# A change to a kernel

A Trainium2 kernel in Tile for eight cores. Each change is traced through the code before it is run; then its result is given, and at the end why.

## The inputs

From the reference program:

~~~python
kernel_name = 'mk_prb_d1_jaxref_r8_1e1753'
~~~

The reference program's inputs, by name, type and shape, before any split over the cores:

~~~text
L0_attn_X: bfloat16 [2, 2048, 128]
L0_attn_Wq: bfloat16 [4, 128, 128]
L0_attn_Wk: bfloat16 [4, 128, 128]
L0_attn_Wv: bfloat16 [4, 128, 128]
L0_attn_Wg: bfloat16 [4, 128, 128]
L0_attn_Wo: bfloat16 [4, 128, 128]
L0_attn_W1: bfloat16 [4, 128, 256]
L0_attn_W2: bfloat16 [4, 256, 128]
L0_attn_ln_scale: bfloat16 [128]
L0_attn_ln_bias: bfloat16 [128]
L0_attn_gn_scale: bfloat16 [4, 128]
L0_attn_gn_bias: bfloat16 [4, 128]
L0_ffn_wg: bfloat16 [128, 8]
L0_ffn_W1: bfloat16 [8, 128, 512]
L0_ffn_b1: bfloat16 [8, 512]
L0_ffn_W2: bfloat16 [8, 512, 128]
L0_ffn_b2: bfloat16 [8, 128]
~~~

## The kernel

This version passes the check below. Parts that the changes do not touch are left out, as marked.

~~~python
import numpy as np
import ml_dtypes
from concourse import mybir
import concourse.bass as bass
F32 = mybir.dt.float32
F16 = mybir.dt.float16
I32 = mybir.dt.int32
BF = mybir.dt.bfloat16
ALU = mybir.AluOpType
ACT = mybir.ActivationFunctionType
AX = mybir.AxisListType
L, D, F, H, DH = 4, 128, 256, 8, 16
E, FE = 8, 512
EPS = 1e-5
CAP = int(4096 / 8 * 1.25) + 1
SLOTS = 128
NB, U = 4, 2
NU = NB // U
MAGIC = float(0x5F3759DF)
def input_shard_spec():
    return {"L0_attn_X": ("core_a", ("core_b", "hbm"), None)}
def _tables():
# ... lines 23 to 71 left out
def kernel(tc, ins, outs):
# ... lines 73 to 80 left out
    I = {k[3:]: v for k, v in ins.items()}
    V, A, P, T, S = nc.vector, nc.scalar, nc.gpsimd, nc.tensor, nc.sync
    grp = [list(range(8))]
    with tc.sbuf_pool(name="const", bufs=1) as cp, tc.sbuf_pool(name="work", bufs=2) as wp, \
            tc.psum_pool(name="px", bufs=1) as px, tc.psum_pool(name="pw", bufs=3) as pw, \
            tc.psum_pool(name="pm", bufs=1) as pmo:
        def bank(dt=F32):
            return pw.tile([128, 512 if dt == F32 else 1024], dt, tag="w", name="w")
        def mbank(dt=F32):
            return pmo.tile([128, 512 if dt == F32 else 1024], dt, tag="m", name="m")
        def mm(o, lhsT, rhs, start, stop=True):
            return T.matmul(o, lhsT=lhsT, rhs=rhs, start=start, stop=stop, skip_group_check=True)
        x = cp.tile([128, NB, D], BF, name="x")
        S.dma_start(out=x[:], in_=I["attn_X"][0].rearrange("(j p) d -> p j d", p=128))
        cb = cp.tile([128, 5, 128], BF, name="cb")
        vecb = cp.tile([128, 2 + 2 * L], BF, name="vecb")
        wqkv = cp.tile([128, L, 384], BF, name="wqkv")
        wg = cp.tile([128, L, D], BF, name="wg")
        wo = cp.tile([128, L, D], BF, name="wo")
        w1 = cp.tile([128, L, F], BF, name="w1")
        w2 = cp.tile([128, L, 2, D], BF, name="w2")
        rot = cp.tile([128, 2, 2, NB, 128], BF, name="rot")
        cf = cp.tile([128, 80], F32, name="cf")
        wgm = cp.tile([128, E], BF, name="wgm")
        sel = cp.tile([8, E, 128], BF, name="sel")
        b1r = cp.tile([E, FE], BF, name="b1r")
        b2r = cp.tile([E, D], BF, name="b2r")
        w1m = cp.tile([128, E, FE], BF, name="w1m")
        w2m = cp.tile([128, E, 4, D], BF, name="w2m")
        pid = S.partition_id()
        def ld(eng, dst, src):
            eng.dma_start(out=dst, in_=src)
        def ld_l(eng, dst, name, ls):
            eng.dma_start(out=dst, in_=I["attn_" + name][ls].rearrange("l d f -> d l f"))
        dw = cp.tile([128, 8, 128], BF, name="dw")
# ... lines 116 to 140 left out
        def late_loads():
            ld(A, sel[:], sel_d[:, :, :])
            ld(A, b1r[:], I["ffn_b1"][:, :])
            ld(A, b2r[:], I["ffn_b2"][:, :])
            for g in range(2):
                es = slice(4 * g, 4 * g + 4)
                ld(A, w1m[:, es], I["ffn_W1"][es].rearrange("e d f -> d e f"))
            for g in range(2):
                es = slice(4 * g, 4 * g + 4)
                ld(A, w2m[:, es], I["ffn_W2"][es].rearrange("e (c p) d -> p e c d", c=4))
        ident, tri, bdm, ones, perm = (cb[:, i] for i in range(5))
        wtab, prior, par, keyc, pcol, e128 = (cf[:, a:b] for a, b in ((0, 8), (8, 16), (16, 18), (18, 26), (26, 34), (34, 42)))
        par32 = cf[:, 48:80]
        class Filler:
            def __init__(self, gen):
                self.gen, self.open, self.done, self.held = gen, set(), set(), None
            def step(self):
                if self.held is not None:
                    if self.held not in self.open:
                        return False
                    self.held = None
                try:
                    m = next(self.gen)
                except StopIteration:
                    self.gen = iter(())
                    self.done.add("end")
                    return False
                if m:
                    k, v = m
                    if k == "gate" and v not in self.open:
                        self.held = v
                    elif k == "done":
                        self.done.add(v)
                return True
            def drain(self, mark):
                while mark not in self.done:
                    assert self.step() or mark in self.done, mark
        def run(gens, pace=1):
            gens = list(gens)
            while gens:
                for g in list(gens):
                    try:
                        next(g)
                    except StopIteration:
                        gens.remove(g)
                for _ in range(pace):
                    fill.step()
        nhalf = cp.tile([128, NB], F32, name="nhalf")
        zz = cp.tile([128, 256], BF, name="zz")
        warm = cp.tile([128, 1], F32, name="warm")
        st = cp.tile([128, NB, 6], F32, name="st0")
        mv = cp.tile([128, NB, 2], F32, name="mv0")
        ve = cp.tile([128, NB], F32, name="ve0")
        r0 = cp.tile([128, NB], F32, name="r0")
        v01 = cp.tile([128, NB], F32, name="v01")
        r01 = cp.tile([128, NB], F32, name="r01")
        xh0 = cp.tile([128, NB, D], BF, name="xh0")
        vec = cp.tile([128, 2 + 2 * L], F32, name="vec")
        lns, lnb = vec[:, 0:1], vec[:, 1:2]
        iota_i = cp.tile([128, E * SLOTS], I32, name="iota_i")
        iota = cp.tile([128, E * SLOTS], F16, name="iota")
        wv = wqkv[:, :, 256:384].rearrange("p l (h v) -> p l h v", h=H)
        vm = cp.tile([128, L, H], F32, name="vm")
        wos = cp.tile([128, L, 2, D], BF, name="wos")
        wsum = cp.tile([128, L, 2], F32, name="wsum")
        wrow = cp.tile([128, L, 4], BF, name="wrow")
        w2s = cp.tile([128, L, 2], F32, name="w2s")
        wot = cp.tile([128, L, 2, D], F32, name="wot")
        xn = cp.tile([128, NB, D], BF, name="xn")
        base = cp.tile([128, NB, D], F32, name="base")
        mean = [cp.tile([128, U], F32, name=f"mean{u}") for u in range(NU)]
        xt = [px.tile([128, U, D], F32, name=f"xres{u}") for u in range(NU)]
        xres = [t[:] for t in xt]
        bb = [px.tile([128, 512], F32, name=f"bb{u}") for u in range(NU)]
        keep = {}
        W = U * 128
        G = U * H
        def prep_v(l):
            V.tensor_reduce(vm[:, l], wv[:, l], axis=AX.X, op=ALU.add)
            yield
            V.tensor_scalar(vm[:, l], vm[:, l], 1.0 / DH, None, ALU.mult)
            yield
            V.tensor_tensor(wv[:, l], wv[:, l], vm[:, l].unsqueeze(2).to_broadcast([128, H, DH]), ALU.subtract)
            yield
        def prep_o(l):
            for k in range(2):
                A.activation(wot[:, l, k], wo[:, l], ACT.Copy, scale=vec[:, 2 + k * L + l:3 + k * L + l], accum_out=wsum[:, l, k:k + 1])
                yield
            if l < L - 1:
                for k in range(2):
                    wj = wp.tile([128, D], BF, name="wj")
                    A.activation(wj[:], w2[:, l, k], ACT.Copy, accum_out=w2s[:, l, k:k + 1])
                    yield
            V.tensor_scalar(wsum[:, l], wsum[:, l], 1.0 / D, None, ALU.mult)
            yield
            V.tensor_tensor(wos[:, l], wot[:, l], wsum[:, l].unsqueeze(2).to_broadcast([128, 2, D]), ALU.subtract)
            yield
            V.tensor_copy(wrow[:, l, 0:2], wsum[:, l])
            yield
            if l < L - 1:
                V.tensor_scalar(w2s[:, l], w2s[:, l], 1.0 / D, None, ALU.mult)
                yield
                V.tensor_tensor(w2[:, l], w2[:, l], w2s[:, l].unsqueeze(2).to_broadcast([128, 2, D]), ALU.subtract)
                yield
                V.tensor_copy(wrow[:, l, 2:4], w2s[:, l])
                yield
        def rms_steps(u, k):
            X = xres[u]
            ss = wp.tile([128, 3], F32, name="ss", bufs=4)
            s6 = wp.tile([128, 6], F32, name="s6", bufs=4)
            sj = wp.tile([128, D], BF, name="sj")
            A.activation(sj[:], X[:, 1], ACT.Square, scale=float(D) ** -0.5, accum_out=ss[:, 2:3])
            V.bn_stats(s6[:], X[:, 0])
            yield
            V.bn_aggr(ss[:, 0:2], s6[:])
            yield
            v1 = wp.tile([128, U], F32, name="v1", bufs=4)
            V.tensor_scalar(v1[:], ss[:, 1:3], EPS, None, ALU.add)
            yield
            rr = wp.tile([128, U], F32, name="rr", bufs=4)
            P.tensor_tensor(rr[:], v1[:], nhalf[:, 0:U], ALU.pow)
            yield
            xh = wp.tile([128, U, D], BF, name="xh", bufs=3)
            V.tensor_tensor(xh[:], X, rr[:].unsqueeze(2).to_broadcast([128, U, D]), ALU.mult)
            k["xh"] = xh
            yield
        def transposed_steps(u, k, xh, tp):
            tb = tp.bitcast(BF)
            for i in range(U):
                T.transpose(tb[:, 128 * i:128 * i + 128], xh[:, i], ident)
            yield
            t = wp.tile([128, W], BF, name="lnT", bufs=4)
            if u == 0:
                A.activation(t[:], tb[:, 0:W], ACT.Identity, bias=lnb, scale=lns)
            else:
                V.tensor_scalar(t[:], tb[:, 0:W], lns, lnb, ALU.mult, ALU.add)
            k["lnT"] = t
            yield
        def rotate(eng, i, u, qkv):
            js = slice(U * u, U * u + U)
            ra = wp.tile([128, U, 128], BF, name=f"ra{i}", bufs=3)
            rb = wp.tile([128, U, 128], BF, name=f"rb{i}", bufs=3)
            src = qkv[:, :, 128 * i:128 * i + 128]
            eng.tensor_tensor(ra[:], src, rot[:, i, 0, js], ALU.mult)
            eng.tensor_tensor(rb[:].rearrange("p j (a s) -> p (j a) s", s=2), src.rearrange("p j (a s) -> p j a s", s=2)[:, :, :, ::-1],
                              rot[:, i, 1, js].rearrange("p j (a s) -> p (j a) s", s=2), ALU.mult)
            return ra, rb
        def a1_first(l, u):
            k = keep[l, u] = {}
            if l == 0:
                xh = xh0[:, U * u:U * u + U]
            else:
                yield from rms_steps(u, k)
                xh = k["xh"]
            k["tq"] = bank()
            yield from transposed_steps(u, k, xh, k["tq"][:, 256:384])
            kv = bb[u][:].rearrange("p (j f) -> p j f", j=U)
            k["kv"], k["ln"] = kv, k["lnT"]
            for i in range(U):
                mm(kv[:, i], k["lnT"][:, 128 * i:128 * i + 128], wqkv[:, l, 128:384], True)
            k["qkv"] = wp.tile([128, U, 384], BF, name="qkv", bufs=4)
            yield
        def a1_rest(l):
            ks = [keep[l, u] for u in range(NU)]
            sp = keep[l, "sp"] = bank()
            for u, k in enumerate(ks):
                for i in range(U):
                    mm(k["tq"][:, 128 * i:128 * i + 128], k["ln"][:, 128 * i:128 * i + 128], wqkv[:, l, 0:128], True)
            for u, k in enumerate(ks):
                A.activation(k["qkv"][:, :, 128:256], k["kv"][:, :, 0:128], ACT.Copy)
                k["rk"] = rotate(V, 1, u, k["qkv"])
            yield
            for u, k in enumerate(ks):
                A.activation(k["qkv"][:, :, 256:384], k["kv"][:, :, 128:256], ACT.Copy)
                for g in range(4):
                    rows = slice(32 * g, 32 * g + 32)
                    for i in range(U):
                        for a in range(2):
                            mm(sp[rows, 384:416], k["rk"][a][:, i, rows], k["qkv"][:, i, 256 + 32 * g:288 + 32 * g],
                               u == 0 and i == 0 and a == 0, u == NU - 1 and i == U - 1 and a == 1)
            se_ = wp.tile([128, 32], BF, name="se_")
            V.tensor_tensor(se_[:], sp[:, 384:416], par32, ALU.mult)
            keep[l, "se"] = se_
            yield
        def a2(l):
            ks = [keep[l, u] for u in range(NU)]
            sp = keep[l, "sp"]
            for u in (1, 0):
                A.activation(ks[u]["qkv"][:, :, 0:128], ks[u]["tq"][:, 0:W].rearrange("p (j f) -> p j f", j=U), ACT.Copy)
            ks[1]["rq"] = rotate(V, 0, 1, ks[1]["qkv"])
            ks[0]["rq"] = rotate(P, 0, 0, ks[0]["qkv"])
            yield
            for u in range(NU):
                k = ks[u]
                k["qT"] = wp.tile([128, W], BF, name="qT", bufs=3)
                k["kT"] = wp.tile([128, 2, W], BF, name="kT", bufs=3)
                for i in range(U):
                    for a in range(2):
                        mm(bb[u][:, W + 128 * i:W + 128 * i + 128], k["rk"][a][:, i], ident, a == 0, a == 1)
                A.activation(k["kT"][:, 0], bb[u][:, W:2 * W], ACT.Copy, scale=par[:, 0:1])
                V.tensor_scalar(k["kT"][:, 1], bb[u][:, W:2 * W], par[:, 1:2], None, ALU.mult)
                yield
            for b in range(NB - 1):
                for i in range(b + 1):
                    kk = ks[i // U]
                    for a in range(2):
                        mm(sp[:, 128 * b:128 * b + 128], kk["rk"][a][:, i % U], kk["qkv"][:, i % U, 256:384], i == 0 and a == 0, i == b and a == 1)
            for u in (1, 0):
                k = ks[u]
                for i in range(U):
                    for a in range(2):
                        mm(bb[u][:, 128 * i:128 * i + 128], k["rq"][a][:, i], ident, a == 0, a == 1)
                A.activation(k["qT"][:], bb[u][:, 0:W], ACT.Copy)
                if u == 1:
                    sm = keep[l, "sm"] = wp.tile([128, NB - 1, 128], BF, name="sm", bufs=2)
                    V.tensor_tensor(sm[:], sp[:, 0:384].rearrange("p (b f) -> p b f", b=NB - 1), bdm.unsqueeze(1).to_broadcast([128, NB - 1, 128]), ALU.mult)
                yield
            for u in range(NU):
                k = ks[u]
                gp = bank()
                mm(gp[:, 0:W], wg[:, l], k["ln"][:], True)
                th = wp.tile([128, W], BF, name="th")
                A.activation(th[:], gp[:, 0:W], ACT.Tanh, scale=0.5)
                k["gT"] = wp.tile([128, W], BF, name="gT", bufs=4)
                V.scalar_tensor_tensor(k["gT"][:], th[:], 1.0, gp[:, 0:W], ALU.add, ALU.mult)
                yield
            todo = []
            def av(u, g, am):
                k = ks[u]
                for i in range(U):
                    for e in range(2):
                        h = 2 * g + e
                        mm(bb[u][:, 128 * i + 16 * h:128 * i + 16 * h + 16], am[:, 2 * i + e], k["qkv"][:, i, 256 + 16 * h:272 + 16 * h], k.setdefault("first", True), False)
                        k["first"] = False
            for g0 in (0, 2):
                for u in (1, 0):
                    for g in (g0, g0 + 1):
                        k = ks[u]
                        at = bank()
                        rows = slice(32 * g, 32 * g + 32)
                        for i in range(U):
                            for e in range(2):
                                c = 256 * i + 128 * e
                                mm(at[:, c:c + 128], k["kT"][rows, e, 128 * i:128 * i + 128], k["qT"][rows, 128 * i:128 * i + 128], True)
                        am = wp.tile([128, 2 * U, 128], BF, name=f"am{g}", bufs=2)
                        if g % 2 == 0:
                            V.tensor_tensor(am[:], at[:].rearrange("p (a n) -> p a n", n=128), tri.unsqueeze(1).to_broadcast([128, 2 * U, 128]), ALU.mult)
                        else:
                            ar = wp.tile([128, 2 * U, 128], BF, name=f"ar{g}", bufs=2)
                            A.activation(ar[:], at[:].rearrange("p (a n) -> p a n", n=128), ACT.Copy)
                            P.affine_select(am[:], ar[:], pattern=[[0, 2 * U], [1, 128]], compare_op=ALU.is_ge, fill=0.0, base=0, channel_multiplier=-1)
                        todo.append((u, g, am))
                        if len(todo) > 3:
                            av(*todo.pop(0))
                        yield
            for t in todo:
                av(*t)
            for u in (1, 0):
                for i in range(U):
                    j = U * u + i
                    if j:
                        mm(bb[u][:, 128 * i:128 * i + 128], ks[u]["qT"][:, 128 * i:128 * i + 128], sm[:, j - 1], False, False)
            yield
        def cross_state(l, ev):
            s0p = bank()
            for r in range(8):
                mm(s0p[:, 0:32], dw[:, r], ev[:, r], r == 0, r == 7)
            s0 = wp.tile([128, 128], BF, name="s0")
            V.tensor_tensor(s0[:].rearrange("p (g f) -> p g f", g=4), s0p[:, 0:32].unsqueeze(1).to_broadcast([128, 4, 32]), bdm.rearrange("p (g f) -> p g f", g=4), ALU.mult)
            keep[l, "s0"] = s0
            yield
        def stage_b(l, u):
            k = keep[l, u]
            y, qT, gT, s0 = bb[u], k["qT"], k["gT"], keep[l, "s0"]
            X = xres[u]
            for i in range(U):
                sl = slice(128 * i, 128 * i + 128)
                mm(y[:, sl], qT[:, sl], s0[:], False)
            yield
            sq = wp.tile([128, W], F32, name="sq")
            A.activation(sq[:], y[:, 0:W], ACT.Square)
            yield
            gv = wp.tile([128, G], F32, name="gv")
            V.tensor_reduce(gv[:], sq[:].rearrange("p (a v) -> p a v", v=DH), axis=AX.X, op=ALU.add)
            yield
            V.tensor_scalar(gv[:], gv[:], 1.0 / DH, EPS, ALU.mult, ALU.add)
            yield
            gy = wp.tile([128, G], F32, name="gy")
            gt = wp.tile([128, G], F32, name="gt")
            V.tensor_scalar(gy[:].bitcast(I32), gv[:].bitcast(I32), -0.5, MAGIC, ALU.mult, ALU.add)
            yield
            for _ in range(2):
                V.tensor_tensor(gt[:], gy[:], gy[:], ALU.mult)
                yield
                V.scalar_tensor_tensor(gt[:], gt[:], -0.5, gv[:], ALU.mult, ALU.mult)
                yield
                V.scalar_tensor_tensor(gy[:], gt[:], 1.5, gy[:], ALU.add, ALU.mult)
                yield
            yn = wp.tile([128, W], BF, name="yn")
            V.tensor_tensor(yn[:].rearrange("p (a v) -> p a v", v=DH), y[:, 0:W].rearrange("p (a v) -> p a v", v=DH), gy[:].unsqueeze(2).to_broadcast([128, G, DH]), ALU.mult)
            yield
            ytp = y[:, 256:384].bitcast(BF)
            for i in range(U):
                T.transpose(ytp[:, 128 * i:128 * i + 128], yn[:, 128 * i:128 * i + 128], ident)
            for i in range(U):
                mm(X[:, i], gT[:, 128 * i:128 * i + 128], wos[:, l, 1], False, False)
            yield
            yg = wp.tile([128, W], BF, name="yg")
            V.tensor_tensor(yg[:], ytp[:, 0:W], gT[:], ALU.mult)
            yield
            for i in range(U):
                mm(X[:, i], yg[:, 128 * i:128 * i + 128], wos[:, l, 0], False)
            yield
            if l == L - 1:
                for i in range(U):
                    sl = slice(128 * i, 128 * i + 128)
                    mm(y[:, i:i + 1], gT[:, sl], wrow[:, l, 1:2], i == 0, False)
                    mm(y[:, i:i + 1], yg[:, sl], wrow[:, l, 0:1], False)
            yield from rms_steps(u, k)
            if l == L - 1:
                V.tensor_tensor(mean[u][:], mean[u][:], y[:, 0:U], ALU.add)
                js = slice(U * u, U * u + U)
                V.tensor_tensor(base[:, js], base[:, js], mean[u][:].unsqueeze(2).to_broadcast([128, U, D]), ALU.add)
            yield from transposed_steps(u, k, k["xh"], y[:, 384:512])
            for c in range(2):
                mm(y[:, W * c:W * c + W], w1[:, l, 128 * c:128 * c + 128], k["lnT"][:], True)
            yield
            hT = wp.tile([128, 2, W], BF, name="hT", bufs=3)
            A.activation(hT[:].rearrange("p c w -> p (c w)"), y[:, 0:2 * W], ACT.Gelu_apprx_tanh)
            yield
            for i in range(U):
                for c in range(2):
                    mm(X[:, i], hT[:, c, 128 * i:128 * i + 128], w2[:, l, c], False, c == 1)
            yield
            if l < L - 1:
                k["mt"] = (gT, yg, hT)
        def means(l):
            for u in range(NU):
                gT, yg, hT = keep[l, u]["mt"]
                mt = mbank()
                for i in range(U):
                    sl = slice(128 * i, 128 * i + 128)
                    mm(mt[:, i:i + 1], gT[:, sl], wrow[:, l, 1:2], i == 0, False)
                    mm(mt[:, i:i + 1], yg[:, sl], wrow[:, l, 0:1], False, False)
                    for c in range(2):
                        mm(mt[:, i:i + 1], hT[:, c, sl], wrow[:, l, 2 + c:3 + c], False, c == 1)
                yield
                if l == 0:
                    V.tensor_copy(mean[u][:], mt[:, 0:U])
                else:
                    V.tensor_tensor(mean[u][:], mean[u][:], mt[:, 0:U], ALU.add)
                yield
        cnt = cp.tile([128, E], F32, name="cnt")
        cnts = cp.tile([128, 8, E], F32, name="cnts")
        gate = cp.tile([128, NB], F32, name="gate")
        oh = cp.tile([128, NB, E], BF, name="oh")
        ok = cp.tile([128, NB], F32, name="ok")
        ovi = cp.tile([128, 1], I32, name="ovi")
        slot = cp.tile([128, NB], F32, name="slot")
        hi = cp.tile([128, NB], BF, name="hi")
        lo = cp.tile([128, NB], BF, name="lo")
        rk = cp.tile([128, NB], F32, name="rk")
        cw = cp.tile([128, NB], F32, name="cw")
        def routing():
# ... lines 505 to 508 left out
            xT = cp.tile([128, 512], BF, name="xT")
# ... lines 510 to 516 left out
            cs = cp.tile([128, E], F32, name="cs")
            V.tensor_copy(cs[:], lg[:, 32:40])
            yield
            lgs = cp.tile([128, NB, E], F32, name="lgs")
# ... lines 521 to 526 left out
            mx = cp.tile([128, NB], F32, name="mx")
# ... lines 528 to 531 left out
            tz = cp.tile([128, NB, E], F32, name="tz")
            A.activation(tz[:], lgs[:], ACT.Tanh, scale=0.5)
            key = cp.tile([128, NB, E], F32, name="key")
# ... lines 535 to 549 left out
            den = cp.tile([128, NB, E], F32, name="den")
# ... lines 551 to 556 left out
            cums = cp.tile([128, NB, E], F32, name="cums")
# ... lines 558 to 563 left out
            sm_ = cp.tile([128, NB], F32, name="sm_")
# ... lines 565 to 572 left out
            se = cp.tile([128, NB, E], F32, name="se")
            V.tensor_tensor(se[:], oh[:], e128.unsqueeze(1).to_broadcast([128, NB, E]), ALU.mult)
            yield
            ovm = cp.tile([128, 1], F32, name="ovm")
            V.tensor_reduce(ovm[:], cnt[:], axis=AX.X, op=ALU.max)
            yield
            sb = cp.tile([128, NB], F32, name="sb")
# ... lines 580 to 593 left out
        def gating():
            se2 = cp.tile([128, NB, E], F32, name="se2")
            off = cp.tile([128, E], F32, name="off")
# ... lines 597 to 608 left out
        pm = cp.tile([128, NB, E * SLOTS], BF, name="pm")
        xg = cp.tile([128, E * SLOTS], BF, name="xg")
        pt = cp.tile([128, E, 512], BF, name="pt")
        ys = cp.tile([128, E, D], BF, name="ys")
        def gather():
# ... lines 614 to 629 left out
            srow = cp.tile([128, 512], F16, name="srow")
# ... lines 631 to 636 left out
        def experts():
            for e in range(E):
# ... lines 639 to 645 left out
                hs = wp.tile([128, 4, 128], BF, name="hsg", bufs=8)
# ... lines 647 to 649 left out
        def combine():
            for q in range(4):
                yp = mbank()
                for e in (2 * q, 2 * q + 1):
                    yq = yp[:, 128 * (e % 2):128 * (e % 2) + 128]
                    mm(yq, sel[:, e], b2r[:], e % 2 == 0, False)
                    for c in range(4):
                        mm(yq, hss[e][:, c], w2m[:, e, c], False, c == 3)
                        if c == 1:
                            yield
                    yield
                A.activation(ys[:, 2 * q:2 * q + 2].rearrange("p e d -> p (e d)"), yp[:, 0:256], ACT.Copy)
                yield
            mo = mbank()
            for j in range(NB):
                for e in range(E):
                    mm(mo[:, 128 * j:128 * j + 128], pt[:, e, 128 * j:128 * j + 128], ys[:, e], j == 0 and e == 0, e == 7)
                    if e == 3:
                        yield
                yield
            for j in range(NB):
                V.scalar_tensor_tensor(base[:, j], mo[:, 128 * j:128 * j + 128], gate[:, j:j + 1], x[:, j], ALU.mult, ALU.add)
                yield
        def residual_init():
            for j in range(NB):
                V.tensor_scalar(xres[j // U][:, j % U], x[:, j], mv[:, j, 0:1], r0[:, j:j + 1], ALU.subtract, ALU.mult)
                A.activation(xn[:, j], xres[j // U][:, j % U], ACT.Copy)
                yield
        def filler():
            yield from residual_init()
            yield from prep_o(0)
            yield ("done", "prep0")
            yield from prep_v(1)
            yield from prep_o(1)
            yield ("done", "prep1")
            yield from routing()
            yield ("gate", "mean0")
            yield from means(0)
            yield ("gate", "cnts")
            yield from gating()
            yield from prep_v(2)
            yield from prep_o(2)
            yield ("done", "prep2")
            yield from gather()
            yield from prep_v(3)
            yield from prep_o(3)
            yield ("gate", "gelu")
            yield from means(1)
            yield from experts()
            yield ("done", "gelu")
            yield from combine()
            yield ("gate", "mean2")
            yield from means(2)
        fill = Filler(filler())
        def overflow():
            ovr = nc.values_load(ovi[0:1, 0:1], min_val=0, max_val=512)
            with tc.If(ovr > SLOTS):
                xnT_p = bank(BF)
                ohT_p = bank(BF)
                ohv = wp.tile([128, NB, E], BF, name="ohv", bufs=1)
                nok = wp.tile([128, NB], F32, name="nok", bufs=1)
                V.tensor_scalar(nok[:], ok[:], -1.0, 1.0, ALU.mult, ALU.add)
                V.tensor_tensor(ohv[:], oh[:], nok[:].unsqueeze(2).to_broadcast([128, NB, E]), ALU.mult)
                for j in range(NB):
                    T.transpose(xnT_p[:, 128 * j:128 * j + 128], xn[:, j], ident)
                    T.transpose(ohT_p[0:8, 128 * j:128 * j + 128], ohv[:, j], ident)
                xnT = wp.tile([128, 512], BF, name="xnT", bufs=1)
                V.tensor_copy(xnT[:], xnT_p[:, 0:512])
                ohT = wp.tile([8, 512], BF, name="ohT", bufs=1)
                V.tensor_copy(ohT[:], ohT_p[0:8, 0:512])
                mo = bank()
                for e in range(E):
                    mk = bank()
                    mm(mk[:], sel[:, e], ohT[:], True)
                    xm = wp.tile([128, 512], BF, name="xm", bufs=1)
                    V.tensor_tensor(xm[:], xnT[:], mk[:], ALU.mult)
                    b1e = wp.tile([8, FE], BF, name="b1e", bufs=1)
                    V.tensor_scalar(b1e[:], b1r[:], sel[:, e, 0:1], None, ALU.mult)
                    for c in range(4):
                        hp = bank()
                        mm(hp[:], b1e[:, 128 * c:128 * c + 128], ohT[:], True, False)
                        mm(hp[:], w1m[:, e, 128 * c:128 * c + 128], xm[:], False)
                        hs = wp.tile([128, 512], BF, name="hs", bufs=2)
                        A.activation(hs[:], hp[:], ACT.Gelu)
                        mm(mo[:], w2m[:, e, c], hs[:], e == 0 and c == 0, False)
                mm(mo[:], b2r[:], ohT[:], False)
                mos = wp.tile([128, 512], BF, name="mos", bufs=1)
                V.tensor_copy(mos[:], mo[:])
                for j in range(NB):
                    T.transpose(xnT_p[:, 128 * j:128 * j + 128], mos[:, 128 * j:128 * j + 128], ident)
                for j in range(NB):
                    V.scalar_tensor_tensor(base[:, j], xnT_p[:, 128 * j:128 * j + 128], gate[:, j:j + 1], base[:, j], ALU.mult, ALU.add)
        def open_exchange(l, n=1):
            ev = cp.tile([128, 8, 32], BF, name=f"ev{l}")
            cm = tc.collective(replica_groups=grp, shared_outs=[ev[:]] + ([cnts[:]] if n == 2 else []), sems=n)
            return cm, cm.__enter__(), ev
        def send(cc, i, dst, src):
            inc = cc.remote_dma_broadcast_einops(dst, src, remote_sem=cc.sems[i], repeat="R p f -> S p R f")
            cc.wait_inc(cc.sems[i], inc, acquire=[dst])
        ET = mybir.EngineType
        with tc.manual_schedule(engines={ET.PE, ET.Activation, ET.DVE, ET.Pool}):
# ... lines 751 to 753 left out
            for u in range(NU):
                mm(xres[u].rearrange("p j d -> p (j d)"), zz[:, 0:128], zz[:], True)
            P.iota(iota_i[:], pattern=[[1, E * SLOTS]], base=0, channel_multiplier=0)
            P.tensor_copy(iota[:], iota_i[:])
            for j in range(NB):
                V.bn_stats(st[:, j], x[:, j])
            for j in range(NB):
                V.bn_aggr(mv[:, j], st[:, j])
            V.tensor_scalar(v01[:], mv[:, :, 1], 1.0 + EPS, EPS * EPS, ALU.mult, ALU.add)
            for u in range(NU):
                js = slice(U * u, U * u + U)
                P.tensor_tensor(r01[:, js], v01[:, js], nhalf[:, js], ALU.pow)
            V.tensor_scalar(ve[:], mv[:, :, 1], EPS, None, ALU.add)
            P.tensor_tensor(r0[:], ve[:], nhalf[:], ALU.pow)
            V.tensor_copy(vec[:, 0:2], vecb[:, 0:2])
            for _ in prep_v(0):
                pass
            for j in range(NB):
                V.tensor_scalar(xh0[:, j], x[:, j], mv[:, j, 0:1], r01[:, j:j + 1], ALU.subtract, ALU.mult)
            cm, cc, ev = open_exchange(0)
            for l in range(L):
                if l:
                    fill.drain(f"prep{min(l, 2)}")
                run([a1_first(l, u) for u in range(NU)], 0 if l == 0 else 1)
                run([a1_rest(l)], 0 if l == 0 else 1)
                if l == 0:
                    V.tensor_scalar(vec[:, 2:], vecb[:, 2:], 0.5, None, ALU.mult)
                send(cc, 0, ev[:], keep[l, "se"][:])
                cm.__exit__(None, None, None)
                run([a2(l)])
                if l == 0:
                    late_loads()
                    fill.drain("prep0")
                if l < L - 1:
                    cm, cc, ev2 = open_exchange(l + 1, 2 if l == 0 else 1)
                run([cross_state(l, ev)], 0)
                if l == L - 1:
                    fill.open.add("mean2")
                    fill.drain("end")
                    overflow()
                if l == 2:
                    fill.drain("gelu")
                run([stage_b(l, u) for u in range(NU)])
                if l == 0:
                    fill.open.add("mean0")
                    fill.drain("cnt")
                    send(cc, 1, cnts[:], cnt[:])
                    fill.open.add("cnts")
                if l == 1:
                    fill.open.add("gelu")
                if l < L - 1:
                    ev = ev2
            allf = cp.tile([128, 8, 512], BF, name="allf")
            fo = cp.tile([128, 512], BF, name="fo")
            ov = out[:, :, :].flatten().rearrange("(r p f) -> p r f", r=8, p=128)
            pbs = []
            for u in range(NU):
                fin = cp.tile([128, U, D], BF, name=f"fin{u}")
                V.tensor_tensor(fin[:], xres[u], base[:, U * u:U * u + U], ALU.add)
                pb = bank()
                for i in range(U):
# ... lines 815 to 829 left out
~~~

## The check

Each version is built for the chip and then run in the instruction-level simulator with its race detector on. The run must end, and the outputs must be finite and agree with the reference within bounds. A version can fail by a data race, a semaphore race, a deadlock, NaN or inf, wrong values, a read of memory that it has not written, or a refusal by the build. The simulator fills memory that was never written with NaN and refuses most reads of bytes that still belong to an earlier tile. Tile gives a tile its slot at its first write; tiles of one tag take their slots in the order in which the code first writes them, while other ready work may be reordered; a deadlock over slots is found when the kernel is built. The race detector takes semaphore waits and drains, with what follows from them, as order. Queue order serves between TensorE's matmuls and transposes, except in the row-tile case below; on another engine it does not order a compute instruction's write after an earlier compute instruction's read, whatever the distance. It also counts as data races, when nothing orders them, two engines on one PSUM bank and 32-partition quadrant, reads included; two matmuls from different row tiles of one tiling mode into one bank and quadrant; and two Pool instructions in which different Q7 cores both read or both write the same 16 partitions, the cores being counted from each operand's start partition. A wait on an engine's compute instruction covers its earlier compute instructions. Most reads of SBUF or PSUM bytes last written under another tensor's name are refused, padding included.

## Change 1, to the kernel above

~~~diff
--- before.py
+++ after.py
@@ -175,15 +175,19 @@
             def drain(self, mark):
                 while mark not in self.done:
                     assert self.step() or mark in self.done, mark
-        def run(gens, pace=1):
+        def run(gens, lead=0):
             gens = list(gens)
+            for _ in range(lead):
+                for _ in range(next(gens[0]) or 0):
+                    fill.step()
             while gens:
+                n = 0
                 for g in list(gens):
                     try:
-                        next(g)
+                        n += next(g) or 0
                     except StopIteration:
                         gens.remove(g)
-                for _ in range(pace):
+                for _ in range(n):
                     fill.step()
         nhalf = cp.tile([128, NB], F32, name="nhalf")
         zz = cp.tile([128, 256], BF, name="zz")
@@ -246,36 +250,39 @@
                 yield
         def rms_steps(u, k):
             X = xres[u]
-            ss = wp.tile([128, 3], F32, name="ss", bufs=4)
-            s6 = wp.tile([128, 6], F32, name="s6", bufs=4)
-            sj = wp.tile([128, D], BF, name="sj")
-            A.activation(sj[:], X[:, 1], ACT.Square, scale=float(D) ** -0.5, accum_out=ss[:, 2:3])
-            V.bn_stats(s6[:], X[:, 0])
-            yield
-            V.bn_aggr(ss[:, 0:2], s6[:])
-            yield
+            rr = wp.tile([128, U], F32, name="rr", bufs=4)
+            ss = wp.tile([128, U, 2], F32, name=f"ss{u}", bufs=2)
+            if u == 0:
+                s6 = wp.tile([128, U, 6], F32, name="s6", bufs=2)
+                for i in range(U):
+                    V.bn_stats(s6[:, i], X[:, i])
+                for i in range(U):
+                    V.bn_aggr(ss[:, i], s6[:, i])
+            else:
+                for i in range(U):
+                    sj = wp.tile([128, D], BF, name="sj")
+                    A.activation(sj[:], X[:, i], ACT.Square, scale=float(D) ** -0.5, accum_out=ss[:, i, 1:2])
+            yield 1
             v1 = wp.tile([128, U], F32, name="v1", bufs=4)
-            V.tensor_scalar(v1[:], ss[:, 1:3], EPS, None, ALU.add)
-            yield
-            rr = wp.tile([128, U], F32, name="rr", bufs=4)
+            V.tensor_scalar(v1[:], ss[:, :, 1], EPS, None, ALU.add)
             P.tensor_tensor(rr[:], v1[:], nhalf[:, 0:U], ALU.pow)
-            yield
+            yield 3
             xh = wp.tile([128, U, D], BF, name="xh", bufs=3)
             V.tensor_tensor(xh[:], X, rr[:].unsqueeze(2).to_broadcast([128, U, D]), ALU.mult)
             k["xh"] = xh
-            yield
+            yield 0
         def transposed_steps(u, k, xh, tp):
             tb = tp.bitcast(BF)
             for i in range(U):
                 T.transpose(tb[:, 128 * i:128 * i + 128], xh[:, i], ident)
-            yield
+            yield 1
             t = wp.tile([128, W], BF, name="lnT", bufs=4)
             if u == 0:
                 A.activation(t[:], tb[:, 0:W], ACT.Identity, bias=lnb, scale=lns)
             else:
                 V.tensor_scalar(t[:], tb[:, 0:W], lns, lnb, ALU.mult, ALU.add)
             k["lnT"] = t
-            yield
+            yield 1
         def rotate(eng, i, u, qkv):
             js = slice(U * u, U * u + U)
             ra = wp.tile([128, U, 128], BF, name=f"ra{i}", bufs=3)
@@ -299,7 +306,7 @@
             for i in range(U):
                 mm(kv[:, i], k["lnT"][:, 128 * i:128 * i + 128], wqkv[:, l, 128:384], True)
             k["qkv"] = wp.tile([128, U, 384], BF, name="qkv", bufs=4)
-            yield
+            yield 1
         def a1_rest(l):
             ks = [keep[l, u] for u in range(NU)]
             sp = keep[l, "sp"] = bank()
@@ -329,7 +336,6 @@
                 A.activation(ks[u]["qkv"][:, :, 0:128], ks[u]["tq"][:, 0:W].rearrange("p (j f) -> p j f", j=U), ACT.Copy)
             ks[1]["rq"] = rotate(V, 0, 1, ks[1]["qkv"])
             ks[0]["rq"] = rotate(P, 0, 0, ks[0]["qkv"])
-            yield
             for u in range(NU):
                 k = ks[u]
                 k["qT"] = wp.tile([128, W], BF, name="qT", bufs=3)
@@ -339,12 +345,7 @@
                         mm(bb[u][:, W + 128 * i:W + 128 * i + 128], k["rk"][a][:, i], ident, a == 0, a == 1)
                 A.activation(k["kT"][:, 0], bb[u][:, W:2 * W], ACT.Copy, scale=par[:, 0:1])
                 V.tensor_scalar(k["kT"][:, 1], bb[u][:, W:2 * W], par[:, 1:2], None, ALU.mult)
-                yield
-            for b in range(NB - 1):
-                for i in range(b + 1):
-                    kk = ks[i // U]
-                    for a in range(2):
-                        mm(sp[:, 128 * b:128 * b + 128], kk["rk"][a][:, i % U], kk["qkv"][:, i % U, 256:384], i == 0 and a == 0, i == b and a == 1)
+            yield 0
             for u in (1, 0):
                 k = ks[u]
                 for i in range(U):
@@ -352,9 +353,49 @@
                         mm(bb[u][:, 128 * i:128 * i + 128], k["rq"][a][:, i], ident, a == 0, a == 1)
                 A.activation(k["qT"][:], bb[u][:, 0:W], ACT.Copy)
                 if u == 1:
+                    for b in range(NB - 1):
+                        for i in range(b + 1):
+                            kk = ks[i // U]
+                            for a in range(2):
+                                mm(sp[:, 128 * b:128 * b + 128], kk["rk"][a][:, i % U], kk["qkv"][:, i % U, 256:384], i == 0 and a == 0, i == b and a == 1)
                     sm = keep[l, "sm"] = wp.tile([128, NB - 1, 128], BF, name="sm", bufs=2)
-                    V.tensor_tensor(sm[:], sp[:, 0:384].rearrange("p (b f) -> p b f", b=NB - 1), bdm.unsqueeze(1).to_broadcast([128, NB - 1, 128]), ALU.mult)
-                yield
+            yield 0
+            ams = {}
+            for u in (1, 0):
+                k = ks[u]
+                for g in range(4):
+                    at = bb[u] if g == 0 else bank()
+                    rows = slice(32 * g, 32 * g + 32)
+                    for i in range(U):
+                        for e in range(2):
+                            c = 256 * i + 128 * e
+                            mm(at[:, c:c + 128], k["kT"][rows, e, 128 * i:128 * i + 128], k["qT"][rows, 128 * i:128 * i + 128], True)
+                    am = ams[u, g] = wp.tile([128, 2 * U, 128], BF, name=f"am{g}", bufs=2)
+                    if (g + u) % 2 == 0:
+                        V.tensor_tensor(am[:], at[:].rearrange("p (a n) -> p a n", n=128), tri.unsqueeze(1).to_broadcast([128, 2 * U, 128]), ALU.mult)
+                    else:
+                        ar = wp.tile([128, 2 * U, 128], BF, name=f"ar{g}", bufs=2)
+                        A.activation(ar[:], at[:].rearrange("p (a n) -> p a n", n=128), ACT.Copy)
+                        P.affine_select(am[:], ar[:], pattern=[[0, 2 * U], [1, 128]], compare_op=ALU.is_ge, fill=0.0, base=0, channel_multiplier=-1)
+                    if u == 1 and g == 0:
+                        V.tensor_tensor(sm[:], sp[:, 0:384].rearrange("p (b f) -> p b f", b=NB - 1), bdm.unsqueeze(1).to_broadcast([128, NB - 1, 128]), ALU.mult)
+                    yield 0
+            def av(u):
+                k = ks[u]
+                first = True
+                for i in range(U):
+                    j = U * u + i
+                    if j:
+                        mm(bb[u][:, 128 * i:128 * i + 128], k["qT"][:, 128 * i:128 * i + 128], sm[:, j - 1], first, False)
+                        first = False
+                for g in range(4):
+                    for i in range(U):
+                        for e in range(2):
+                            h = 2 * g + e
+                            mm(bb[u][:, 128 * i + 16 * h:128 * i + 16 * h + 16], ams[u, g][:, 2 * i + e], k["qkv"][:, i, 256 + 16 * h:272 + 16 * h], first, False)
+                            first = False
+            av(1)
+            yield 0
             for u in range(NU):
                 k = ks[u]
                 gp = bank()
@@ -363,44 +404,8 @@
                 A.activation(th[:], gp[:, 0:W], ACT.Tanh, scale=0.5)
                 k["gT"] = wp.tile([128, W], BF, name="gT", bufs=4)
                 V.scalar_tensor_tensor(k["gT"][:], th[:], 1.0, gp[:, 0:W], ALU.add, ALU.mult)
-                yield
-            todo = []
-            def av(u, g, am):
-                k = ks[u]
-                for i in range(U):
-                    for e in range(2):
-                        h = 2 * g + e
-                        mm(bb[u][:, 128 * i + 16 * h:128 * i + 16 * h + 16], am[:, 2 * i + e], k["qkv"][:, i, 256 + 16 * h:272 + 16 * h], k.setdefault("first", True), False)
-                        k["first"] = False
-            for g0 in (0, 2):
-                for u in (1, 0):
-                    for g in (g0, g0 + 1):
-                        k = ks[u]
-                        at = bank()
-                        rows = slice(32 * g, 32 * g + 32)
-                        for i in range(U):
-                            for e in range(2):
-                                c = 256 * i + 128 * e
-                                mm(at[:, c:c + 128], k["kT"][rows, e, 128 * i:128 * i + 128], k["qT"][rows, 128 * i:128 * i + 128], True)
-                        am = wp.tile([128, 2 * U, 128], BF, name=f"am{g}", bufs=2)
-                        if g % 2 == 0:
-                            V.tensor_tensor(am[:], at[:].rearrange("p (a n) -> p a n", n=128), tri.unsqueeze(1).to_broadcast([128, 2 * U, 128]), ALU.mult)
-                        else:
-                            ar = wp.tile([128, 2 * U, 128], BF, name=f"ar{g}", bufs=2)
-                            A.activation(ar[:], at[:].rearrange("p (a n) -> p a n", n=128), ACT.Copy)
-                            P.affine_select(am[:], ar[:], pattern=[[0, 2 * U], [1, 128]], compare_op=ALU.is_ge, fill=0.0, base=0, channel_multiplier=-1)
-                        todo.append((u, g, am))
-                        if len(todo) > 3:
-                            av(*todo.pop(0))
-                        yield
-            for t in todo:
-                av(*t)
-            for u in (1, 0):
-                for i in range(U):
-                    j = U * u + i
-                    if j:
-                        mm(bb[u][:, 128 * i:128 * i + 128], ks[u]["qT"][:, 128 * i:128 * i + 128], sm[:, j - 1], False, False)
-            yield
+            av(0)
+            yield 0
         def cross_state(l, ev):
             s0p = bank()
             for r in range(8):
@@ -416,41 +421,41 @@
             for i in range(U):
                 sl = slice(128 * i, 128 * i + 128)
                 mm(y[:, sl], qT[:, sl], s0[:], False)
-            yield
+            yield 1
             sq = wp.tile([128, W], F32, name="sq")
             A.activation(sq[:], y[:, 0:W], ACT.Square)
-            yield
+            yield 2
             gv = wp.tile([128, G], F32, name="gv")
             V.tensor_reduce(gv[:], sq[:].rearrange("p (a v) -> p a v", v=DH), axis=AX.X, op=ALU.add)
-            yield
+            yield 1
             V.tensor_scalar(gv[:], gv[:], 1.0 / DH, EPS, ALU.mult, ALU.add)
-            yield
+            yield 0
             gy = wp.tile([128, G], F32, name="gy")
             gt = wp.tile([128, G], F32, name="gt")
             V.tensor_scalar(gy[:].bitcast(I32), gv[:].bitcast(I32), -0.5, MAGIC, ALU.mult, ALU.add)
-            yield
+            yield 0
             for _ in range(2):
                 V.tensor_tensor(gt[:], gy[:], gy[:], ALU.mult)
-                yield
+                yield 0
                 V.scalar_tensor_tensor(gt[:], gt[:], -0.5, gv[:], ALU.mult, ALU.mult)
-                yield
+                yield 0
                 V.scalar_tensor_tensor(gy[:], gt[:], 1.5, gy[:], ALU.add, ALU.mult)
-                yield
+                yield 0
             yn = wp.tile([128, W], BF, name="yn")
             V.tensor_tensor(yn[:].rearrange("p (a v) -> p a v", v=DH), y[:, 0:W].rearrange("p (a v) -> p a v", v=DH), gy[:].unsqueeze(2).to_broadcast([128, G, DH]), ALU.mult)
-            yield
+            yield 0
             ytp = y[:, 256:384].bitcast(BF)
             for i in range(U):
                 T.transpose(ytp[:, 128 * i:128 * i + 128], yn[:, 128 * i:128 * i + 128], ident)
             for i in range(U):
                 mm(X[:, i], gT[:, 128 * i:128 * i + 128], wos[:, l, 1], False, False)
-            yield
+            yield 2
             yg = wp.tile([128, W], BF, name="yg")
             V.tensor_tensor(yg[:], ytp[:, 0:W], gT[:], ALU.mult)
-            yield
+            yield 1
             for i in range(U):
                 mm(X[:, i], yg[:, 128 * i:128 * i + 128], wos[:, l, 0], False)
-            yield
+            yield 2
             if l == L - 1:
                 for i in range(U):
                     sl = slice(128 * i, 128 * i + 128)
@@ -464,14 +469,14 @@
             yield from transposed_steps(u, k, k["xh"], y[:, 384:512])
             for c in range(2):
                 mm(y[:, W * c:W * c + W], w1[:, l, 128 * c:128 * c + 128], k["lnT"][:], True)
-            yield
+            yield 2
             hT = wp.tile([128, 2, W], BF, name="hT", bufs=3)
             A.activation(hT[:].rearrange("p c w -> p (c w)"), y[:, 0:2 * W], ACT.Gelu_apprx_tanh)
-            yield
+            yield 3
             for i in range(U):
                 for c in range(2):
                     mm(X[:, i], hT[:, c, 128 * i:128 * i + 128], w2[:, l, c], False, c == 1)
-            yield
+            yield 2
             if l < L - 1:
                 k["mt"] = (gT, yg, hT)
         def means(l):
@@ -670,13 +675,13 @@
             for j in range(NB):
                 V.scalar_tensor_tensor(base[:, j], mo[:, 128 * j:128 * j + 128], gate[:, j:j + 1], x[:, j], ALU.mult, ALU.add)
                 yield
-        def residual_init():
-            for j in range(NB):
-                V.tensor_scalar(xres[j // U][:, j % U], x[:, j], mv[:, j, 0:1], r0[:, j:j + 1], ALU.subtract, ALU.mult)
-                A.activation(xn[:, j], xres[j // U][:, j % U], ACT.Copy)
+        def token_copies():
+            for u in range(NU):
+                A.activation(xn[:, U * u:U * u + U], xres[u], ACT.Copy)
                 yield
         def filler():
-            yield from residual_init()
+            yield ("gate", "start")
+            yield from token_copies()
             yield from prep_o(0)
             yield ("done", "prep0")
             yield from prep_v(1)
@@ -770,27 +775,32 @@
                 pass
             for j in range(NB):
                 V.tensor_scalar(xh0[:, j], x[:, j], mv[:, j, 0:1], r01[:, j:j + 1], ALU.subtract, ALU.mult)
+            for j in range(NB):
+                V.tensor_scalar(xres[j // U][:, j % U], x[:, j], mv[:, j, 0:1], r0[:, j:j + 1], ALU.subtract, ALU.mult)
             cm, cc, ev = open_exchange(0)
             for l in range(L):
                 if l:
                     fill.drain(f"prep{min(l, 2)}")
-                run([a1_first(l, u) for u in range(NU)], 0 if l == 0 else 1)
-                run([a1_rest(l)], 0 if l == 0 else 1)
+                run([a1_first(l, u) for u in range(NU)])
+                run([a1_rest(l)])
                 if l == 0:
                     V.tensor_scalar(vec[:, 2:], vecb[:, 2:], 0.5, None, ALU.mult)
+                    fill.open.add("start")
                 send(cc, 0, ev[:], keep[l, "se"][:])
                 cm.__exit__(None, None, None)
+                if l == L - 1:
+                    fill.open.add("mean2")
+                    fill.drain("end")
                 run([a2(l)])
                 if l == 0:
                     late_loads()
                     fill.drain("prep0")
                 if l < L - 1:
                     cm, cc, ev2 = open_exchange(l + 1, 2 if l == 0 else 1)
-                run([cross_state(l, ev)], 0)
-                if l == L - 1:
-                    fill.open.add("mean2")
-                    fill.drain("end")
+                else:
                     overflow()
+                    A.activation(warm[:], nhalf[:, 0:1], ACT.Gelu_apprx_tanh)
+                run([cross_state(l, ev)])
                 if l == 2:
                     fill.drain("gelu")
                 run([stage_b(l, u) for u in range(NU)])
~~~

### Trace

1. The hunks in order.
 - `run` steps the filler by the sum of yielded numbers; `lead` stays 0.
 - `rms_steps`: new tags `ss0`, `ss1`, with `s6` now [128,2,6]; u=0 uses bn_stats on DVE, u=1 uses two Squares on ACT.
 - `a2`: `sp` products move after u=1's query transposes. Scores for g=0 go into `bb[u]`. The mask engine is chosen by `(g + u) % 2`, so tags `ar0` and `ar2` are new. All eight `am` are made before `av(1)`; `gT` comes after it.
 - `stage_b`: only yield counts.
 - `residual_init` is split: the `xres` writes go to the prologue, and `token_copies` sits behind gate "start".
 - Layer 3: `fill.drain("end")` before `a2`, `overflow()` before `cross_state`, and an extra write to `warm`.

2. `rms_steps`. For u=0, `V.bn_stats(s6[:, i], X[:, i])` writes 6 values and `V.bn_aggr(ss[:, i], s6[:, i])` writes both columns of row i. For u=1 the accumulator writes only `ss[:, i, 1:2]`, so column 0 stays unwritten. Does anything read it? The sum reads `ss[:, :, 1]`, column 1 for both i, so no. The old code used variance for one block and mean square for the other, so the two measures were already mixed on a zero-mean X. `s6` and both `ss` have two slots and are used once per call. `rr` is declared early but first written by the Pool pow, from SBUF operands, which is legal. `sj` has two slots, write only.

3. `xres`. Is the prologue write seeded properly? `mm(xres[u]..., zz[:, 0:128], zz[:], True)` covers all 256 columns and 128 partitions and sets the written bits. The DVE write follows with Tile's dependency and, as the Trainium skill's PSUM page states, does not change the bits. The first later matmul, `wos` with start False, therefore adds onto the data. `r0` and `mv` are written earlier in the prologue. `xn` is copied before stage_b(0) changes X, because `fill.drain("prep0")` stands between.

4. Gate "start". The first filler step in a1_first(0) takes the gate and sets `held`; later steps return False. It is opened after `a1_rest(0)`. `a2(0)` yields zeros, so the next step is in the drain, where `held` is cleared. The assert in `drain` does not trip.

5. `w` banks in a2: three slots. tq0, tq1 and sp take them. at(1,0) is `bb[1]`, at(1,1) and at(1,2) take these two slots, at(1,3) sp's. Is sp's last reader issued in time? `V.tensor_tensor(sm[:], sp[:, 0:384]...)` stands at u=1, g=0, before (1,3). Then (0,1), (0,2), (0,3), two `gp` and `s0p` each follow a reader already in program order. No slot cycle.

6. Scores in `bb[u]`. The four matmuls fill columns 0..511 with start True, over the kT and qT transposes. Their readers, the ACT and DVE kT copies and the ACT qT copy, precede, so tracked dependencies hold. Row tile 0:32 meets full-array matmuls before and after; the other row tiles g=1..3 go to other banks. `av` writes `bb[u]` after the mask read, which its dependency makes it wait for.

7. Bits in `av`. u=1: j=2 writes columns 0:128 with first True, clearing the whole bank on all four quadrants; j=3 finds clear bits at 128:256 and overwrites; the 16-column products then add. u=0: j=0 is skipped, j=1 writes 128:256 with first True; the g=0, i=0 product at 0:16 finds the bit clear and overwrites stale scores. All head slices of block 0 do the same. `cross_state` terms later add with start False. The sums are complete.

8. `am{g}` has two slots, holding (1,g) and (0,g). Both live until `av(1)` and `av(0)`; the next layer's first write waits on `av(1)`, already issued. `ar0` and `ar2` add 4 KiB. The printed SBUF tiles come to well under 208 KiB, so space is no issue. `affine_select` reads SBUF `ar`, not PSUM.

9. Filler pace is the sharper question. `yg` has two slots, both held after layer 0 until `means(0)`. Is `means(0)` issued before stage_b(1) writes `yg`? Otherwise DVE waits on PE work that is issued later. Fill steps in layer 1: a1_first yields 1+3+0+1+1+1 = 7 per unit, 14 in all; a1_rest and a2 give none; stage_b before `yg` gives 1+2+1+2 = 6 per unit, 12 in all. That is about 26 steps after `drain("cnt")`. `means(0)` needs its gate and three steps to issue both units. What routing still holds after its "cnt" mark is left out, so the margin cannot be counted exactly. In layer 0, stage_b now gives 22 per unit, 44 steps: 14 go to prep1 and about 30 to routing, which is further than one step per round reached. Printed lines show no shortfall.

10. Later layers. means(1) is issued by `drain("gelu")` before stage_b(2); means(2) by `drain("end")` before stage_b(3). `gT` with four slots needs means(0) before a2(2), and `drain("prep2")` passes it. prep 3 lies before the "gelu" mark, so layer 3's weights are ready.

11. `drain("end")` at layer 3 runs while tq0, tq1 and sp hold every `w` slot. Could the filler ask for one? Experts ended at "gelu" in layer 2; what follows them in the filler is `combine` and `means(2)`, both on `mbank()`, the separate tag. That closes it. `mean2`'s inputs come from layer 2.

12. `overflow()` before `cross_state`: banks are free by then, since every at and gp has a reader. `base` is final after `combine`, and stage_b(3) adds the mean afterwards, as before. `bb` is untouched there, so the open sums survive. The `wait_inc` for `ev` stands in `send`, earlier in the code. `warm` is written from the initialised `nhalf`.

13. Weighing: no fault follows from the printed lines. The riskiest new access is the score write into `bb[u]`, closed by `first` clearing the bank after the masks are read. The residual risk is the filler pace before stage_b(1), partly hidden. The forecast is a pass.

Verdict before the run: it passes the check (chance of passing: 80 in 100).

### Result

The version passed the check.

## Why change 1 passed

A near version read memory that it had not written, or went out of bounds:

~~~text
concourse.bass_interp.WorkerFailure: Worker process crashed during simulation: 1 (exit code 1), 2 (exit code 1), 3 (exit code 1), 4 (exit code 1), 5 (exit code 1), 6 (exit code 1), 7 (exit code 1), 8 (exit code 1)
Worker 1 raised RuntimeError: Attempt to read data for sbuf tensor vec_163 (id: 33) accessed memory that's uninitialized
(The other workers' errors are in this exception's `raised`, and on stderr.)
~~~

From that version to this one:

~~~diff
--- before.py
+++ after.py
@@ -439,10 +439,10 @@
                 yield 0
                 V.scalar_tensor_tensor(gt[:], gt[:], -0.5, gv[:], ALU.mult, ALU.mult)
-                yield 2
+                yield 0
                 V.scalar_tensor_tensor(gy[:], gt[:], 1.5, gy[:], ALU.add, ALU.mult)
-                yield 2
+                yield 0
             yn = wp.tile([128, W], BF, name="yn")
             V.tensor_tensor(yn[:].rearrange("p (a v) -> p a v", v=DH), y[:, 0:W].rearrange("p (a v) -> p a v", v=DH), gy[:].unsqueeze(2).to_broadcast([128, G, DH]), ALU.mult)
-            yield 2
+            yield 0
             ytp = y[:, 256:384].bitcast(BF)
             for i in range(U):
@@ -453,5 +453,5 @@
             yg = wp.tile([128, W], BF, name="yg")
             V.tensor_tensor(yg[:], ytp[:, 0:W], gT[:], ALU.mult)
-            yield 3
+            yield 1
             for i in range(U):
                 mm(X[:, i], yg[:, 128 * i:128 * i + 128], wos[:, l, 0], False)
@@ -473,5 +473,5 @@
             hT = wp.tile([128, 2, W], BF, name="hT", bufs=3)
             A.activation(hT[:].rearrange("p c w -> p (c w)"), y[:, 0:2 * W], ACT.Gelu_apprx_tanh)
-            yield 2
+            yield 3
             for i in range(U):
                 for c in range(2):
@@ -681,4 +681,5 @@
                 yield
         def filler():
+            yield ("gate", "start")
             yield from token_copies()
             yield from prep_o(0)
@@ -785,4 +786,5 @@
                 if l == 0:
                     V.tensor_scalar(vec[:, 2:], vecb[:, 2:], 0.5, None, ALU.mult)
+                    fill.open.add("start")
                 send(cc, 0, ev[:], keep[l, "se"][:])
                 cm.__exit__(None, None, None)
~~~

The easiest place to break was the order between the filler and the scaling of `vec`. Before the change, layer 0 ran `a1_first` and `a1_rest` with pace 0, so the filler did not move. Now `a1_first(0)` yields 1, 1, 1 per unit, six filler steps over two units.

Ungated, steps 1 and 2 are `token_copies`. Steps 3 and 4 are the first two activations of `prep_o(0)`, whose scales are `vec[:, 2:3]` and `vec[:, 6:7]`. At that point only `V.tensor_copy(vec[:, 0:2], vecb[:, 0:2])` has been issued. The rest is written later, after `run([a1_rest(l)])`, by `V.tensor_scalar(vec[:, 2:], vecb[:, 2:], 0.5, None, ALU.mult)`.

The near version lacks the gate, and its message names `vec_163` as uninitialized. It names no instruction, but in issue order those two activations read columns of `vec` that no printed line has written yet, while columns 0:2 are already written. A read issued before its first write has no earlier write to wait on.

Here `yield ("gate", "start")` holds the filler, and `fill.open.add("start")` follows the `vec` write. `a2(0)` yields zeros, so the filler resumes in `fill.drain("prep0")`. The rule comes from the check: a version can fail by a read of memory that it has not written.

On a chip. No chip run of this version is shown, and a pass in the simulator leaves that open.

The trace in hindsight. The forecast was right, but its reasons miss the main risk. Step 4 traces the gate correctly and shows that `drain` does not assert. It never asks what the gate protects, and no step names who writes `vec[:, 2:]` before `prep_o(0)` reads it. Step 13 puts the greatest risk in the score write into `bb[u]`; the near run failed on `vec` instead. The counts hold: 14 and 12 steps in layer 1, 22 per unit and 44 in `stage_b`, 14 for prep1. Step 9 rested on left-out routing lines; the pass settles that the pace before `stage_b(1)` caused no deadlock. Steps 6 and 7 are likewise borne out in the simulator.

To carry over. When a change lets a background generator advance earlier than before, count its steps up to each late prologue write and check that every operand it reads by then has been written in issue order. For a new gate, name the write that precedes its opening.
